# A change to a kernel

A Trainium2 kernel in raw Bass. Each change is traced through the code before it is run; then its result is given, and at the end why.

## The inputs

The reference program's inputs, by name, type and shape:

~~~text
x: float32 [12500, 256]
src: int32 [200000]
dst: int32 [200000]
edge_weight1: float32 [200000, 1]
L0_gnn_Wq: float32 [256, 256]
L0_gnn_Wk: float32 [256, 256]
L0_gnn_Wv: float32 [256, 256]
L0_gnn_Wp: float32 [256, 256]
L0_gnn_bp: float32 [256]
L0_gnn_ln1_g: float32 [256]
L0_gnn_ln1_b: float32 [256]
L0_gnn_ln2_g: float32 [256]
L0_gnn_ln2_b: float32 [256]
L0_gnn_W1: float32 [256, 1024]
L0_gnn_b1: float32 [1024]
L0_gnn_W2: float32 [1024, 256]
L0_gnn_b2: float32 [256]
L1_gnn_W_lin: float32 [256, 256]
L1_gnn_b_lin: float32 [256]
L1_gnn_W_gat: float32 [256, 256]
L1_gnn_attn_l: float32 [8, 32]
L1_gnn_attn_r: float32 [8, 32]
L1_gnn_gat_bias: float32 [256]
~~~

## The kernel

This version passes the check below. Parts that the changes do not touch are left out, as marked.

~~~python
from contextlib import ExitStack
import concourse.bass as bass
from concourse import mybir
F32 = mybir.dt.float32
I32 = mybir.dt.int32
ALU = mybir.AluOpType
ACT = mybir.ActivationFunctionType
AXX = mybir.AxisListType.X
P = 128
N, D, H, E = 12500, 256, 8, 200000
HD = D // H
FFN = 4 * D
FC = FFN // P
NT = -(-N // P)
NPAD = NT * P
SPAN = 2 * P
NSPAN = -(-E // SPAN)
ST = 8
CH = 2 * ST
RW = CH + 1
NB = -(-(NSPAN + NT) // ST)
NS = NB * ST
LC = -(-NSPAN // P)
HV = H * (HD + 1)
KVW = D + HV
FTW = HV + H
WIDTH = (KVW, FTW)
OHG = 10
EVS = 3
DIV = (1 << 16) // 20 + 1
BIG = 1.0e30
EPS = 1e-5
NOWHERE = 1 << 20
SLOTS = (20, 32)
LAND = (2, 4)
RLAG = (6, 10)
FR = 6
# ... lines 38 to 40 left out
    def __init__(self, eng, sem, per):
        self.eng, self.sem, self.per, self.k, self.n = eng, sem, per, 0, 0
    def start(self, n):
        self.k, self.n = 0, n
    def did(self, ins):
        ins.then_inc(self.sem, 1)
        self.k += 1
    def sync(self):
        self.eng.wait_ge(self.sem, self.n * self.per + self.k)
    def seq(self, ins):
        self.did(ins)
        self.sync()
    def end(self):
        assert self.k == self.per, (self.k, self.per)
class Blk:
    def __init__(self, n, layer):
        self.n, self.layer, self.c = n, layer, n + layer * NB
        self.par, self.half = n % 2, n // 2
        self.live = 0 <= n < NB
    def on(self, k):
        return Blk(self.n + k, self.layer)
def step_at(B, s):
    return B.on(s // ST), s % ST
def tiles(eng, turn):
    def at(t, quad, lap):
        turn(t, [(quad - k) % 4 for k in range(3)], [lap - (quad < k) for k in range(3)])
    for t in range(8):
        at(t, t % 4, t // 4)
    with eng.Fori(2, NT // 4) as i:
        for quad in range(4):
            at(4 * i + quad, quad, i)
    for t in range(NT // 4 * 4, NT + 2):
        at(t, t % 4, t // 4)
def m_turns(eng, turn):
    for t in range(6):
        turn(t)
    with eng.Fori(6, NT) as t:
        turn(t)
    for t in range(NT, NT + 4):
        turn(t)
def on(k, t):
    return not isinstance(t, int) or k <= t < NT + k
def wait(eng, sem, count):
    if isinstance(count, int) and count <= 0:
        return
    eng.wait_ge(sem, count)
def build(nc, x, last, edges, span_src, Wq, Wk, Wv, Wp, bp, g1, b1n, g2, b2n, W1, b1, W2, b2,
          Wl, bl, Wg, al, ar, gb, out):
    ctx = ExitStack()
    with ctx:
        def sb(name, shape, dt=F32):
            return ctx.enter_context(nc.sbuf_tensor(name, shape, dt))
        def sem(name):
            return ctx.enter_context(nc.semaphore(name))
        def dram(name, shape):
            return nc.dram_tensor(name, shape, F32, kind="Internal").ap()
        kv_tab = dram("kv_tab", (NPAD, KVW))
        q_tab = dram("q_tab", (NPAD, D))
        h_tab = dram("h_tab", (NPAD, D))
        ft_tab = dram("ft_tab", (NPAD, FTW))
# ... lines 101 to 121 left out
        GW = max(n * 2 * w for n, w in zip(SLOTS, WIDTH))
# ... lines 123 to 127 left out
        span_row = sb("span_row", [P, LC])
        qs = sb("qs", [P, ST, D])
        erq = sb("erq", [P, ST, H])
        oh = sb("oh", [P, OHG, 4, P])
# ... lines 132 to 143 left out
        S = sb("S", [P, P])
# ... lines 145 to 147 left out
        U = sb("U", [1, H * RW + 1])
        Y = sb("Y", [1, H * RW + 1])
# ... lines 150 to 153 left out
        rm = sb("rm", [P, 2, H])
        df = sb("df", [P, P])
        ex = sb("ex", [P, 2, P])
        bank = [ctx.enter_context(nc.psum_tensor(f"bank{i}", [P, 512], F32)) for i in range(8)]
        used = [0]
        def carve(n):
            a = used[0]
            used[0] += n
            assert used[0] <= GW
            return Gf[:, a:a + n]
        st = sb("st", [P, 4, 6])
        mv = sb("mv", [P, 4, 2])
        vr = sb("vr", [P, 8])
        w_v = carve(2 * D).rearrange("p (k n) -> p k n", k=2)
        w_kq = carve(4 * D).rearrange("p (k n) -> p k n", k=2)
        xts, hts, hTs, kvos, qos, qns = [[carve(w) for _ in range(4)] for w in (D, D, D, KVW, D, D)]
        recf = carve(LC * 6 * P)
        last_row = carve(LC * P).bitcast(I32)[0:1, :]
        free_row = slot_row[0:1, 0:NSPAN]
        slot_rows = (slot_row[32:33, :], tile_row[64:65, :])
        ready_rows = (tile_row[32:33, :], tile_row[96:97, :])
        rec = recf.rearrange("p (c f) -> p c f", c=LC)
        reci = recf.bitcast(I32).rearrange("p (c f) -> p c f", c=LC)
        used[0] = 0
        w_p = carve(2 * D).rearrange("p (k n) -> p k n", k=2)
        w_1 = carve(2 * FFN).rearrange("p (k n) -> p k n", k=2)
        w_2 = carve(FC * D).rearrange("p (k n) -> p k n", k=FC)
        w_lge = carve(2 * (D + 2 * H)).rearrange("p (k n) -> p k n", k=2)
        w_lt, blr, v_lge = carve(4 * P), carve(2 * P), carve(D + 2 * H)
        w_ge = carve(2 * (D + 2 * H)).rearrange("p (k n) -> p k n", k=2)
        v_bp, v_g1, v_b1n, v_g2, v_b2n, v_b2, v_al, v_ar, v_blr = [carve(D) for _ in range(9)]
        v_b1, v_bl = carve(FC), carve(2)
        xt, ht, xb, hb, h1b = [carve(D) for _ in range(5)]
        at_in, at, atT, den = carve(HV), carve(D), carve(D), carve(2 * H)
        y, y2, h1, h1T, gT = carve(D), carve(D), carve(D), carve(D), carve(FFN)
        z, z2, xm, h2, h2T, xmb = [carve(D) for _ in range(6)]
        fo, wtmp = carve(FTW), carve(D)
        used[0] = 0
        w_l = steps[:, 0:2 * D].rearrange("p (k n) -> p k n", k=2)
        v_gb = steps[:, 2 * D:3 * D]
        fin_h = [carve(D) for _ in range(FR)]
        fin_in, fin_xm = [[carve(w) for _ in range(FR)] for w in (HV, D)]
        fin_a, fin_b, fin_p, fin_o, fin_d = [[carve(w) for _ in range(3)] for w in (D, D, D, D, 2 * H)]
        ohs = [v[:, k * SPAN:(k + 1) * SPAN] for v in (oht[:, :, :, :].rearrange("p a k n -> p (a k n)"),
                                                       prod[:, :, :, :].rearrange("p a k n -> p (a k n)")) for k in range(4)]
        dloc, lk, bm = [v[:, :, :].rearrange("p (b s) k -> p b (s k)", s=ST) for v in (dlocs, lks, bms)]
        ohf = oh[:, :, :, :].rearrange("p a c n -> p (a c n)")
        accf = acc[:, :, :, :].rearrange("p a s n -> p (a s n)")
        cmp_ = [(ohf if c < 5 else accf)[:, (c % 5) * NS:(c % 5 + 1) * NS] for c in range(LC)]
        dsts = accf[:, 2 * NS:4 * NS].bitcast(I32).rearrange("p (u k) -> p u k", k=2)
        mtv = accf[:, 2 * NS:4 * NS].rearrange("p (u k) -> p u k", k=2)
        prevs = lks[:, :, :].bitcast(I32)
        span_of = absd[:, :, :, :].rearrange("p a k n -> p (a k n)")[:, 0:NS]
        sel = qs[:, 0:LC, :]
        cmpe = [ev[:, :, :, :].rearrange("p a k n -> p (a k n)")[:, c * NT:(c + 1) * NT] for c in range(LC)]
        S_ = {}
        for name in """const_made gather_free stats_made setup_loaded path_dve path_pe w_loaded
            q_x0 q_x1 q_x2 q_x3 q_dve q_rstd q_relu q_tr q_hT q_mm q_ka q_st0 q_st1 q_st2 q_st3 q_vq
            rec_ld rec_f slots sel_made x_mm x_cp fields mask_made er_made tables span_rdy rows_rdy
            m_w m_wge m_acc m_h m_x m_dve0 m_dve1 m_dve2 m_var1 m_var2 m_var3 m_rs1 m_rs2 m_rs3
            m_tr0 m_tr1 m_tr2 m_cp0 m_cp1 m_cp2 m_mm0 m_mm1 m_mm2 m_w1 m_gelu f_tr f_cp f_mm f_w
            m_sxm m_sh2 m_sft m_rdacc m_fo m_xmb f_lin m_xb m_hb m_h1b f_in0 f_in1 f_in2 f_in3 f_in4 f_in5 f_max f_rec f_att f_bias f_lr f_out f_st0 f_st1 f_st2""".split():
            S_[name] = sem(name)
        E_ = {}
        for name in """arep_made pat ats_made ohd oh_made oht_tr
            oht_cp oh0_made qexp prodd redd sadd smade s_tr scan_a rows_mm rows_cp row carried xy_cp cols_mm scan_b rx_made
            r_exp r_mm rm_made m_tr dmade ex_made ev_made agg accd resc init0 init1""".split():
            E_[name] = sem(name)
        qld = [sem(f"qld{s}") for s in range(ST)]
        acs = [[sem(f"acs{layer}{p}") for p in range(2)] for layer in range(2)]
        gat = [[sem(f"gat{p}_{s}") for s in range(ST)] for p in range(2)]
        def gathered(layer, m):
            return 32 * (m // (2 * ST) + 1 + layer * len(range(m % (2 * ST), NSPAN, 2 * ST)))
        def ohs_made(B, s):
            return 4 * NB + B.n * ST + s + 1
        def onehot(B, s):
            return oh[:, (B.c * 4 + s // 2) % OHG, 2 * (s % 2):2 * (s % 2) + 2, :]
        def weighed(B, s):
            return ev[:, (B.c * ST + s) % EVS, :, :]
        def sums_bank(B, s):
            return bank[(4, 5, 1)[(B.c * ST + s) % 3]][:, 0:HV]
        ROW = 3
        M0, M1, M2 = 2, 5, 8
        QN = 3
        block = ctx.enter_context(nc.Block())
        def hc(ap):
            return ap.rearrange("p (h c) -> p h c", h=H)
        def hv(ap):
            return ap.rearrange("p (h w) -> p h w", h=H)
        @block.sync
        def _(sp):
            sp.dma_start(last_i[:, :], last.rearrange("(p c) -> p c", c=LC)).then_inc(S_["setup_loaded"], 16)
            sp.dma_start(last_row, last.rearrange("(o n) -> o n", o=1)).then_inc(S_["setup_loaded"], 16)
            for w, src in ((w_v, Wv), (w_kq[:, :, 0:D], Wk), (w_kq[:, :, D:2 * D], Wq)):
                sp.dma_start(w, src.rearrange("(k p) n -> p k n", p=P)).then_inc(S_["w_loaded"], 16)
            for c in range(LC):
                sp.dma_start(reci[:, c, :], edges[c * P:(c + 1) * P, :]).then_inc(S_["rec_ld"], 16)
            sp.dma_start(srcs[:, :, :].rearrange("p m k -> p (m k)"), span_src).then_inc(S_["m_w"], 16)
            def q_load(t, k):
                wait(sp, S_["q_dve"], QN * (t - 3))
                sp.dma_start(xts[k], x[bass.ds(t * P, P), :]).then_inc(S_[f"q_x{k}"], 16)
            def q_store(t, k):
                sp.wait_ge(S_["q_relu"], t + 1)
                sp.dma_start(h_tab[bass.ds(t * P, P), :], hts[k]).then_inc(S_[f"q_st{k}"], 16)
                sp.wait_ge(S_["q_vq"], t + 1)
                sp.wait_ge(S_["q_ka"], 2 * t + 2)
                sp.dma_start(kv_tab[bass.ds(t * P, P), :], kvos[k]).then_inc(S_[f"q_st{k}"], 16)
                sp.dma_start(q_tab[bass.ds(t * P, P), :], qos[k]).then_inc(S_[f"q_st{k}"], 16)
            def q_turn(t, k):
                if not isinstance(t, int) or t + 3 < NT:
                    q_load(t + 3, (k + 3) % 4)
                if not isinstance(t, int) or t >= 2:
                    q_store(t - 2, (k + 2) % 4)
            for t in range(3):
                q_load(t, t)
            for t in range(4):
                q_turn(t, t)
            sp.wait_ge(S_["rec_f"], LC)
            sp.dma_start(dst_tab[SPAN:].rearrange("(c p n) -> p c n", c=LC, p=P),
                         rec[:, :, 0:SPAN]).then_inc(S_["rec_ld"], 16)
            with sp.Fori(1, (NT - 3) // 4) as i:
                for k in range(4):
                    q_turn(4 * i + k, k)
            for t in range((NT - 3) // 4 * 4, NT + 2):
                q_turn(t, t % 4)
            for k in range(4):
                sp.wait_ge(S_[f"q_st{k}"], 48 * len(range(k, NT, 4)))
            sp.wait_ge(S_["path_dve"], 1)
            def q_rows(B, s):
                t = sp.value_load(tile_row[0:1, bass.ds(B.n * ST + s, 1)], min_val=0, max_val=NT - 1)
                wait(sp, E_["qexp"], (B.c - 1) * ST + s + 1)
                sp.dma_start(qs[:, s, :], q_tab[bass.ds(t * P, P), :]).then_inc(qld[s], 16)
            def spans_of(layer, b):
                base = layer * (NSPAN + 1)
                return nc.values_load_multi_w_load_instructions(
                    ready_rows[layer][:, b * ST:(b + 1) * ST], engines=[mybir.EngineType.SP], min_val=base + 1,
                    max_val=base + NSPAN + 1)[1]
            def landed(n):
                sp.wait_ge(S_["span_rdy"], n)
                sp.sem_inc(S_["rows_rdy"], 1)
            def q_phase():
                sp.wait_ge(S_["tables"], 8)
                for u in range(NS + RLAG[0]):
                    if u < NS:
                        q_rows(Blk(u // ST, 0), u % ST)
                    v = u - RLAG[0]
                    if v >= 0:
                        if v % ST == 0:
                            n = spans_of(0, v // ST)
                        landed(n[v % ST])
                for par in range(2):
                    sp.wait_ge(acs[0][par], 32 * (NB // 2))
            q_phase()
            for w, src in ((w_p, Wp), (w_1, W1), (w_2, W2), (w_l, Wl), (w_ge[:, :, 0:D], Wg)):
                sp.dma_start(w, src.rearrange("(k p) n -> p k n", p=P)).then_inc(S_["m_w"], 16)
            for v, src in ((v_bp, bp), (v_g1, g1), (v_b1n, b1n), (v_g2, g2), (v_b2n, b2n), (v_b2, b2),
                           (v_al, al), (v_ar, ar), (v_blr, bl), (v_gb, gb)):
                sp.dma_start(v, src.partition_broadcast(P)).then_inc(S_["m_w"], 16)
            for v, src in ((v_b1, b1), (v_bl, bl)):
                sp.dma_start(v, src.rearrange("(c p) -> p c", p=P),
                             allow_slow_non_contiguous=True).then_inc(S_["m_w"], 16)
            def m_turn(t):
                if not isinstance(t, int) or t < NT:
                    wait(sp, S_["m_rdacc"], t)
                    e = sp.value_load(endstep[0:1, bass.ds(t, 1)], min_val=0, max_val=NS * P - 4 * P + 3)
                    sp.dma_start(at_in, sums[bass.ds(e, P, step=4), :]).then_inc(S_["m_acc"], 16)
                    wait(sp, S_["m_hb"], t)
                    sp.dma_start(ht, h_tab[bass.ds(t * P, P), :]).then_inc(S_["m_h"], 16)
                if not isinstance(t, int) or 2 <= t <= NT + 1:
                    wait(sp, S_["m_xb"], t - 2)
                    sp.dma_start(xt, x[bass.ds((t - 2) * P, P), :]).then_inc(S_["m_x"], 16)
                if not isinstance(t, int) or t >= 4:
                    u = t - 4
                    sp.wait_ge(S_["m_cp2"], u + 1)
                    sp.dma_start(h2t_tab[bass.ds(u * P, P), :], h2T).then_inc(S_["m_sh2"], 16)
                    sp.wait_ge(S_["m_xmb"], u + 1)
                    sp.dma_start(xm_tab[bass.ds(u * P, P), :], xmb).then_inc(S_["m_sxm"], 16)
                    sp.wait_ge(S_["m_fo"], 3 * u + 3)
                    sp.dma_start(ft_tab[bass.ds(u * P, P), :], fo).then_inc(S_["m_sft"], 16)
            m_turns(sp, m_turn)
            sp.wait_ge(S_["m_sxm"], 16 * NT)
            sp.wait_ge(S_["m_sh2"], 16 * NT)
            sp.wait_ge(S_["m_sft"], 16 * NT)
            def dst_rows(B, s, n):
                p, r = step_at(B, s - ST)
                if p.live:
                    sp.wait_ge(E_["oht_cp"], ohs_made(p, r))
                sp.dma_start(qs[:, s, :], dst_tab[bass.ds(n * SPAN, SPAN)].partition_broadcast(P)).then_inc(qld[s], 16)
            def span_rows(b):
                return nc.values_load_multi_w_load_instructions(
                    ready_rows[0][:, b * ST:(b + 1) * ST], engines=[mybir.EngineType.SP], min_val=1, max_val=NSPAN + 1,
                    skip_runtime_bounds_check_because="a step's span is one of the spans or the one after them")[1]
            sp.wait_ge(S_["rec_ld"], 16 * (LC + 1))
            for u in range(NS + RLAG[1]):
                if u < NS:
                    if u % ST == 0:
                        at = span_rows(u // ST)
                    dst_rows(Blk(u // ST, 1), u % ST, at[u % ST])
                v = u - RLAG[1]
                if v >= 0:
                    if v % ST == 0:
                        n = spans_of(1, v // ST)
                    landed(n[v % ST])
            for par in range(2):
                sp.wait_ge(acs[1][par], 32 * (NB // 2))
            def f_load(t):
                k = t % FR
                wait(sp, S_["f_att"], t - FR + 1)
                e = sp.value_load(endstep[0:1, bass.ds(t, 1)], min_val=0, max_val=NS * P - 4 * P + 3)
                sp.dma_start(fin_in[k], sums[bass.ds(e, P, step=4), :]).then_inc(S_[f"f_in{k}"], 16)
            for t in range(NT):
                f_load(t)
# ... lines 366 to 368 left out
        def _(pool):
# ... lines 370 to 384 left out
            def rstd(k, ready, n, done):
                pool.wait_ge(ready, n + 1)
                pool.tensor_tensor(vr[:, 2 * k + 1:2 * k + 2], vr[:, 2 * k:2 * k + 1], mhalf[:, :],
                                   ALU.pow).then_inc(done, 1)
# ... lines 389 to 391 left out
            def gathers(layer):
                tab = (kv_tab, ft_tab)[layer]
                for m in range(NSPAN + LAND[layer]):
                    if m < NSPAN:
                        old = m - SLOTS[layer]
                        if old >= 0:
                            if old % ST == 0:
                                free = nc.values_load_multi_w_load_instructions(
                                    free_row[0:1, old:min(old + ST, NSPAN)], engines=[mybir.EngineType.Pool],
                                    min_val=layer * NS + 1, max_val=layer * NS + NS)[1]
                            pool.wait_ge(E_["ev_made"], free[old % ST])
                            pool.sem_inc(S_["gather_free"], 1)
                        elif m == 0:
                            pool.sem_inc(S_["gather_free"], 1)
                        for k in range(2):
                            pool.indirect_dma_start(
                                out=rows[layer][:, m % SLOTS[layer], k, :], out_offset=None, in_=tab,
                                in_offset=bass.IndirectOffsetOnAxis(ap=srcs[:, m, k:k + 1], axis=0),
                            ).then_inc(gat[m // ST % 2][m % ST], 16)
                    n = m - LAND[layer]
# ... lines 412 to 454 left out
        def _(act):
            def copy(o, i_, s):
                act.activation(o, i_, ACT.Copy).then_inc(s, 1)
# ... lines 458 to 460 left out
                if not isinstance(t, int) or t < NT:
                    act.wait_ge(S_["q_dve"], QN * (t + 1))
                    wait(act, S_[f"q_st{a}"], 48 * laps[0])
                    act.activation(hts[a], qns[a], ACT.Relu).then_inc(S_["q_relu"], 1)
                if not isinstance(t, int) or 1 <= t <= NT:
                    act.wait_ge(S_["q_tr"], t)
                    wait(act, S_["q_mm"], t - 4)
                    copy(hTs[b], bank[b % 2][:, 0:D], S_["q_hT"])
                if not isinstance(t, int) or t >= 2:
                    act.wait_ge(S_["q_mm"], t - 1)
                    wait(act, S_[f"q_st{c}"], 48 * laps[2])
                    copy(kvos[c][:, 0:D], bank[2 + c % 2][:, 0:D], S_["q_ka"])
                    act.activation(qos[c], bank[2 + c % 2][:, D:2 * D], ACT.Copy,
                                   scale=float(HD) ** -0.5).then_inc(S_["q_ka"], 1)
                if isinstance(t, int) and t < 6:
                    step_records(t)
            def step_records(e):
                o = (dsts, prevs, bms)[e // 2]
                act.wait_ge(S_["x_mm"], e + 1)
                copy(o[:, 0:512, e % 2], bank[6][:, :], S_["x_cp"])
                copy(o[:, 512:NS, e % 2], bank[7][:, 0:NS - 512], S_["x_cp"])
            for c in range(LC):
                act.wait_ge(S_["rec_ld"], 16 * LC)
                copy(rec[:, c, 0:4 * P], reci[:, c, 0:4 * P], S_["rec_f"])
            tiles(act, q_turn)
            def distances(B, g):
                for k in range(4):
                    act.activation(absd[:, g % 2, k, :], lane[:, :], ACT.Abs, scale=-1.0,
                                   bias=dloc[:, B.n, 4 * g + k:4 * g + k + 1]).then_inc(E_["ohd"], 1)
            def onehots(B, g):
                act.wait_ge(E_["ohd"], 16 * B.c + 4 * g + 4)
                wait(act, E_["agg"], B.c * ST + 2 * g + 2 - 2 * OHG)
                act.activation(oh[:, (B.c * 4 + g) % OHG, :, :].rearrange("p c n -> p (c n)"),
                               absd[:, g % 2, :, :].rearrange("p c n -> p (c n)"), ACT.Relu, scale=-1.0,
                               bias=ones[:, 0:1]).then_inc(E_["oh_made"], 1)
            def turned(B, g):
                act.wait_ge(E_["oht_tr"], B.c * 4 + g + 1)
                if g == 2:
                    act.wait_ge(E_["oh0_made"], 2 * B.c + 2)
                copy(oht[:, g % 2, :, :].rearrange("p c n -> p (c n)"), bank[0][:, :], E_["oht_cp"])
            def first_node(B):
                act.wait_ge(E_["oht_cp"], ohs_made(B, 0) if B.layer else B.c * 4 + 1)
                copy(oh0[:, B.par, 0:1], oht[:, 0, 0, 0:1], E_["oh0_made"])
                act.activation(oh0[:, B.par, 1:2], oht[:, 0, 0, 0:1], ACT.Identity, scale=-1.0,
                               bias=ones[:, 0:1]).then_inc(E_["oh0_made"], 1)
            def link_rows(B):
                act.activation(hc(arep[:, :]), lk[:, B.n, :].unsqueeze(1).to_broadcast([P, H, CH]), ACT.Copy,
                               scale=-BIG).then_inc(E_["arep_made"], 1)
            def factors(B):
                act.wait_ge(E_["r_mm"], B.c + 1)
                act.wait_ge(E_["oh0_made"], 2 * B.c + 2)
                act.activation(rm[:, B.par, :], bank[7][:, 392:392 + H], ACT.Identity, scale=oh0[:, B.par, 0:1],
                               bias=oh0[:, B.par, 1:2]).then_inc(E_["rm_made"], 1)
            def carried(B):
                copy(wlf[0:1, 1, 0:H * RW].rearrange("p (h c) -> p h c", c=RW)[:, :, 0],
                     U[0:1, 0:H * RW].rearrange("p (h c) -> p h c", c=RW)[:, :, CH], E_["carried"])
            def links(B):
                act.wait_ge(E_["pat"], B.c + 1)
                act.activation(ats[:, 0:P], bank[7][:, 0:P], ACT.Copy,
                               accum_out=wa[:, 0:1]).then_inc(E_["ats_made"], 1)
            def row_values(B):
                act.wait_ge(E_["rows_mm"], B.c + 1)
                copy(wlf[0:1, :, 1:].rearrange("p q (h c) -> p q h c", c=RW)[:, :, :, 0:CH],
                     bank[7][0:1, 0:3 * P].rearrange("p (q h c) -> p q h c", q=3, c=CH), E_["rows_cp"])
            def entering(B):
                act.wait_ge(E_["row"], ROW * B.c + 2)
                copy(xy[0:1, 0, :].rearrange("p (h c) -> p h c", c=CH),
                     U[0:1, 0:H * RW].rearrange("p (h c) -> p h c", c=RW)[:, :, 0:CH], E_["xy_cp"])
                copy(xy[0:1, 1, :].rearrange("p (h c) -> p h c", c=CH),
                     Y[0:1, 1:].rearrange("p (h c) -> p h c", c=RW)[:, :, 1:RW], E_["xy_cp"])
            def rescale(B):
                act.wait_ge(E_["row"], ROW * B.c + 3)
                act.activation(rx[:, :], ct[:, :], ACT.Relu).then_inc(E_["rx_made"], 1)
                act.wait_ge(E_["rx_made"], B.c + 1)
                act.activation(rexp[:, :], rx[:, :], ACT.Exp, scale=-1.0).then_inc(E_["r_exp"], 1)
            def weights(B):
                act.wait_ge(E_["dmade"], B.c + 1)
                act.activation(ex[:, B.par, :], df[:, :], ACT.Exp).then_inc(E_["ex_made"], 1)
            def sum_store(layer, B, h):
                act.wait_ge(E_["accd"], B.c * ST + 4 * h + 4)
                r = (2 * B.n + h) * 4 * P
                act.dma_start(sums[r:r + 4 * P, :].rearrange("(p j) w -> p j w", j=4),
                              acc[:, B.par, 4 * h:4 * h + 4, :]).then_inc(acs[layer][B.par], 16)
            def er_rows(B, s):
                v = act.value_load(tile_row[0:1, bass.ds(B.n * ST + s, 1)], min_val=0, max_val=NT - 1)
                act.wait_ge(E_["qexp"], (B.c - 1) * ST + s + 1)
                copy(erq[:, s, :], er_all[:, bass.ds(v * H, H)], S_["er_made"])
            def edge_phase(layer):
                def turn(B):
                    A = B.on(-1)
                    for s in range(ST):
                        if s == 1 and A.live:
                            row_values(A)
                        if s == 2 and A.live:
                            rescale(A)
                        if s == 4 and A.live:
                            factors(A)
                        if s == 4 and B.live:
                            link_rows(B)
                        if s == 6 and B.live:
                            links(B)
                            if B.on(1).live:
                                first_node(B.on(1))
                        if s % 2 == 0:
                            C, r = step_at(B, s + 4)
                            if C.live and layer == 0:
                                turned(C, r // 2)
                            C, r = step_at(B, s + 6)
                            if C.live:
                                distances(C, r // 2)
                        else:
                            C, r = step_at(B, s + 5)
                            if C.live:
                                onehots(C, r // 2)
                        C, r = step_at(B, s - 15)
                        if C.live and r % 4 == 3:
                            sum_store(layer, C, r // 4)
                        if layer == 1:
                            C, r = step_at(B, s + 4)
                            if C.live:
                                er_rows(C, r)
                        if s == 1 and A.live:
                            entering(A)
                            carried(A)
                        if s == 3 and A.live:
                            weights(A)
                z = Blk(0, layer)
                if layer == 1:
                    for s in range(4):
                        er_rows(z, s)
                for g in range(3):
                    distances(z, g)
                    onehots(z, g)
                for g in range(2 if layer == 0 else 0):
                    turned(z, g)
                first_node(z)
                for b in range(NB + 2):
                    turn(Blk(b, layer))
            act.wait_ge(S_["fields"], 5)
            edge_phase(0)
            act.wait_ge(S_["m_w"], 16 * 18)
            def m_turn(t):
                if on(2, t):
                    act.wait_ge(S_["m_tr1"], t - 1)
                    copy(h1T, bank[4][:, 0:D], S_["m_cp1"])
                if on(2, t):
                    u = t - 2
                    for f in range(FC):
                        if f % 4 == 0:
                            act.wait_ge(S_["m_w1"], 2 * u + f // 4 + 1)
                        act.activation(gT[:, f * P:(f + 1) * P], bank[2 + f // 4][:, (f % 4) * P:(f % 4 + 1) * P],
                                       ACT.Gelu, bias=v_b1[:, f:f + 1]).then_inc(S_["m_gelu"], 1)
                if on(0, t):
                    act.wait_ge(S_["m_tr0"], t + 1)
                    copy(atT, bank[4][:, 0:D], S_["m_cp0"])
# ... lines 616 to 623 left out
            def folded():
                for c in range(2):
                    act.activation(blr[:, c * P:(c + 1) * P], ones[:, :], ACT.Copy,
                                   scale=v_bl[:, c:c + 1]).then_inc(S_["f_cp"], 1)
                act.wait_ge(S_["f_tr"], 1)
                copy(w_lt, bank[6][:, :], S_["f_cp"])
                act.wait_ge(S_["f_mm"], 1)
                for b, w in ((5, w_lge[:, 0, :]), (7, w_lge[:, 1, :]), (3, v_lge)):
                    copy(w, bank[b][:, 0:D + 2 * H], S_["f_w"])
# ... lines 633 to 647 left out
        def _(pe):
            def mm(o, a, r, first=True, end=True):
                return nc.tensor.matmul(o, a, r, start=first, stop=end)
            def tr(o, i_):
                return nc.tensor.transpose(o, i_, ident[:, :])
            pe.wait_ge(S_["const_made"], 8)
            pe.wait_ge(S_["path_pe"], 2 * LC)
# ... lines 655 to 680 left out
            def step_records(e):
                if e == 0:
                    pe.wait_ge(S_["rec_f"], LC)
                    pe.wait_ge(S_["sel_made"], LC)
                wait(pe, S_["x_cp"], 2 * e)
                for j in range(LC):
                    w = min(P, NS - j * P)
                    o = bank[6 + j // 4][:, j % 4 * P:j % 4 * P + w]
                    if j:
                        mm(o, rec[:, j - 1, e * P:(e + 1) * P], sel[:, j - 1, P:P + w], True, False)
                    m = mm(o, rec[:, j, e * P:(e + 1) * P], sel[:, j, 0:w], j == 0, True)
                m.then_inc(S_["x_mm"], 1)
            tiles(pe, q_turn)
            def turns(B, g):
                pe.wait_ge(E_["oh_made"], B.c * 4 + g + 1)
                wait(pe, E_["oht_cp"], B.c * 4 + g)
                for k in range(4):
                    m = tr(bank[0][:, k * P:(k + 1) * P], oh[:, (B.c * 4 + g) % OHG, k, :])
                m.then_inc(E_["oht_tr"], 1)
            def spread(layer, B, s):
# ... lines 701 to 704 left out
                if layer == 0:
                    pe.wait_ge(qld[s], 16 * (B.n + 1))
                else:
                    pe.wait_ge(S_["er_made"], B.n * ST + s + 1)
                if layer == 0:
                    wait(pe, E_["prodd"], B.c * ST + s - 1)
                else:
                    p, r = step_at(B, s - 2)
                    wait(pe, E_["sadd"], 9 * p.n + r + 1)
                for k in range(2):
                    if layer == 0:
                        m = mm(bank[2 + s % 2][:, k * D:(k + 1) * D], oht[:, (s // 2) % 2, 2 * (s % 2) + k, :], qs[:, s, :])
                    else:
                        m = mm(bank[2 + s % 2][:, k * H:(k + 1) * H], ohs[s][:, k * P:(k + 1) * P], erq[:, s, :])
                m.then_inc(E_["qexp"], 1)
            def agg(B, s):
                pe.wait_ge(E_["ev_made"], B.c * ST + s + 1)
                o = sums_bank(B, s)
                mm(o, onehot(B, s)[:, 0, :], weighed(B, s)[:, 0, :], True, False)
                mm(o, onehot(B, s)[:, 1, :], weighed(B, s)[:, 1, :], False, True).then_inc(E_["agg"], 1)
            def scores_turned(B):
                pe.wait_ge(E_["smade"], B.c + 1)
                tr(bank[6][:, 1:P + 1], S[:, :]).then_inc(E_["s_tr"], 1)
            def row_values(B):
                pe.wait_ge(E_["scan_a"], 2 * B.c + 2)
                for q, v in enumerate((wa[:, 0:1], scan1[:, P - 1:P], scan2[:, 0:1])):
                    m = tr(bank[7][0:1, q * P:(q + 1) * P], v)
                m.then_inc(E_["rows_mm"], 1)
            def columns(B):
                pe.wait_ge(E_["xy_cp"], 2 * B.c + 2)
                nc.tensor.transpose(bank[7][:, 384:385], xy[0:1, 0, :], ident[0:1, 0:1])
                nc.tensor.transpose(bank[7][:, 385:386], xy[0:1, 1, :], ident[0:1, 0:1]).then_inc(E_["cols_mm"], 1)
            def maxima_turned(B):
                pe.wait_ge(E_["scan_b"], 2 * B.c + 2)
                tr(bank[6][:, 2 * P:3 * P], scan2[:, 1:P + 1]).then_inc(E_["m_tr"], 1)
            def rescale(B):
                pe.wait_ge(E_["r_exp"], B.c + 1)
                mm(bank[7][:, 392:392 + H], ones[0:1, :], rexp[0:1, :]).then_inc(E_["r_mm"], 1)
            def links_turned(B):
                pe.wait_ge(E_["arep_made"], B.c + 1)
                tr(bank[7][:, 0:P], arep[:, :]).then_inc(E_["pat"], 1)
            def edge_phase(layer):
                def turn(B):
                    A = B.on(-1)
# ... lines 749 to 771 left out
                z = Blk(0, layer)
                for g in range(2 if layer == 0 else 0):
                    turns(z, g)
                for s in range(2):
# ... lines 776 to 781 left out
                def turned(b, at_, src, done):
                    tr(bank[b][:, at_:at_ + P], src[:, 0:P])
                    tr(bank[b][:, at_ + P:at_ + D], src[:, P:D]).then_inc(done, 1)
                def product(o, a, w, done):
                    for c in range(2):
                        m = mm(o, a[:, c * P:(c + 1) * P], w[:, c, :], c == 0, c == 1)
                    m.then_inc(done, 1)
# ... lines 789 to 824 left out
            def folded(product):
                for j in range(2):
                    for i in range(2):
                        m = tr(bank[6][:, (2 * j + i) * P:(2 * j + i + 1) * P], w_l[:, i, j * P:(j + 1) * P])
                m.then_inc(S_["f_tr"], 1)
                pe.wait_ge(S_["f_cp"], 3)
                pe.wait_ge(S_["m_wge"], 1)
                for i, b in ((0, 5), (1, 7)):
                    for j in range(2):
                        mm(bank[b][:, 0:D + 2 * H], w_lt[:, (2 * j + i) * P:(2 * j + i + 1) * P], w_ge[:, j, :],
                           j == 0, j == 1)
                product(bank[3][:, 0:D + 2 * H], blr, w_ge, S_["f_mm"])
# ... lines 837 to 847 left out
        def _(dve):
            V = nc.vector
            dve.wait_ge(S_["const_made"], 8)
            dve.wait_ge(S_["setup_loaded"], 32)
            def fresh(ch):
                ch.did(V.memset(wlf[:, :, :], -BIG))
                ch.did(V.memset(bank[6][:, 0:1], -BIG))
                ch.seq(V.memset(acc[:, 1, ST - 1, :], 0.0))
# ... lines 856 to 909 left out
            def fields(k):
                if k == 0:
                    dve.wait_ge(S_["x_cp"], 12)
                    V.tensor_tensor(lks[:, :, :], dsts, prevs, ALU.not_equal).then_inc(S_["fields"], 1)
                    V.scalar_tensor_tensor(dlocs[:, :, :], tile_of[:, :].unsqueeze(2).to_broadcast([P, NS, 2]), -float(P),
                                           dsts, ALU.mult, ALU.add).then_inc(S_["fields"], 1)
                else:
                    dve.wait_ge(S_["fields"], k + 1)
                if k == 0:
# ... lines 919 to 951 left out
            def masks():
                V.tensor_scalar(free_row, free_row, float(NS), None, ALU.add).then_inc(S_["tables"], 1)
                V.scalar_tensor_tensor(bms[:, :, :], dlocs[:, :, :], -float(P - 1), dlocs[:, :, :],
                                       ALU.add, ALU.mult).then_inc(S_["mask_made"], 1)
                dve.wait_ge(S_["mask_made"], 1)
                V.tensor_scalar(bms[:, :, :], bms[:, :, :], 0.0, -BIG, ALU.is_gt, ALU.mult).then_inc(S_["mask_made"], 1)
            tiles(dve, q_turn)
            def slots(layer, u):
                return nc.values_load_multi_w_load_instructions(
                    slot_rows[layer][:, u:u + ST], engines=[mybir.EngineType.DVE], min_val=0,
                    max_val=(SLOTS[layer] - 1) * 2 * WIDTH[layer],
                    skip_runtime_bounds_check_because="one of the slots of the ring")[1]
            def step_rows(layer, at):
                return Gf[:, bass.ds(at, 2 * WIDTH[layer])].rearrange("p (c w) -> p c w", c=2)
            def product(B, s, at):
                u = B.c * ST + s
                dve.wait_ge(S_["rows_rdy"], u + 1)
                dve.wait_ge(E_["qexp"], u + 1)
                V.tensor_tensor(prod[:, s % 2, :, :], step_rows(0, at)[:, :, 0:D],
                                bank[2 + s % 2][:, :].rearrange("p (k n) -> p k n", k=2),
                                ALU.mult).then_inc(E_["prodd"], 1)
            def reduce(B, s):
                dve.wait_ge(E_["prodd"], B.c * ST + s + 1)
                V.tensor_reduce(hc(sred[:, :])[:, :, 2 * s:2 * s + 2].rearrange("p h c -> p c h"),
                                prod[:, s % 2, :, :].rearrange("p k (h w) -> p k h w", h=H), AXX,
                                ALU.add).then_inc(E_["redd"], 1)
            def scores(layer, B):
                if layer == 0:
                    dve.wait_ge(E_["redd"], B.c * ST + ST)
                else:
                    dve.wait_ge(E_["sadd"], 9 * B.n + 9)
                V.tensor_tensor(hc(S[:, :]), hc((sred, slk)[layer][:, :]),
                                bm[:, B.n, :].unsqueeze(1).to_broadcast([P, H, CH]),
                                ALU.add).then_inc(E_["smade"], 1)
            def el_er(B, s, at):
                dve.wait_ge(S_["rows_rdy"], B.c * ST + s + 1)
                dve.wait_ge(E_["qexp"], B.c * ST + s + 1)
                V.tensor_tensor(hc(sred[:, :])[:, :, 2 * s:2 * s + 2], step_rows(1, at)[:, :, HV:FTW].rearrange("p c h -> p h c"),
                                bank[2 + s % 2][:, 0:2 * H].rearrange("p (c h) -> p h c", h=H),
                                ALU.add).then_inc(E_["sadd"], 1)
            def members(B, s):
                dve.wait_ge(qld[s], 16 * (NB + B.n + 1))
                p, r = step_at(B, s - ST)
                if p.live:
                    dve.wait_ge(E_["qexp"], p.c * ST + r + 1)
                    if s == 0:
                        dve.wait_ge(E_["oh0_made"], 2 * p.c + 2)
                V.tensor_scalar(ohs[s], qs[:, s, :], tile_of[:, B.n * ST + s:B.n * ST + s + 1], None,
                                ALU.is_equal).then_inc(E_["oht_cp"], 1)
            def leaky(B):
                dve.wait_ge(E_["sadd"], 9 * B.n + 8)
                V.scalar_tensor_tensor(slk[:, :], sred[:, :], 0.2, sred[:, :],
                                       ALU.mult, ALU.max).then_inc(E_["sadd"], 1)
            def chunk_scans(B):
                dve.wait_ge(E_["s_tr"], B.c + 1)
                dve.wait_ge(E_["ats_made"], B.c + 1)
                V.tensor_tensor_scan(scan1[:, :], ats[:, 0:P], bank[6][:, 1:P + 1], -BIG,
                                     ALU.add, ALU.max).then_inc(E_["scan_a"], 1)
                V.tensor_tensor_scan(scan2[:, P::-1], ats[:, P::-1], bank[6][:, P::-1], -BIG,
                                     ALU.add, ALU.max).then_inc(E_["scan_a"], 1)
            def row_scans(B):
                r = Chain(dve, E_["row"], ROW)
                r.start(B.c)
                dve.wait_ge(E_["rows_cp"], B.c + 1)
                w_, l_, f_ = [wlf[0:1, q, :] for q in range(3)]
                n = H * RW
                r.did(V.tensor_tensor_scan(U[0:1, 0:n], w_[:, 0:n], l_[:, 0:n], -BIG, ALU.add, ALU.max))
                r.seq(V.tensor_tensor_scan(Y[0:1, n:0:-1], w_[:, n:0:-1], f_[:, n:0:-1], -BIG,
                                           ALU.add, ALU.max))
                u_ = U[0:1, 0:n].rearrange("p (h c) -> p h c", c=RW)
                y_ = Y[0:1, 1:].rearrange("p (h c) -> p h c", c=RW)
                r.did(V.tensor_tensor(ct[:, :], y_[:, :, 0], u_[:, :, 0], ALU.subtract))
                r.end()
            def whole_scans(B):
                dve.wait_ge(E_["cols_mm"], B.c + 1)
                V.tensor_tensor_scan(scan1[:, :], ats[:, 0:P], bank[6][:, 1:P + 1], bank[7][:, 384:385],
                                     ALU.add, ALU.max).then_inc(E_["scan_b"], 1)
                dve.wait_ge(E_["scan_b"], 2 * B.c + 1)
                V.tensor_tensor_scan(scan2[:, P:0:-1], ats[:, P:0:-1], scan1[:, P - 1::-1],
                                     bank[7][:, 385:386], ALU.add, ALU.max).then_inc(E_["scan_b"], 1)
            def below_maximum(B):
                dve.wait_ge(E_["m_tr"], B.c + 1)
                V.tensor_tensor(df[:, :], S[:, :], bank[6][:, 2 * P:3 * P],
                                ALU.subtract).then_inc(E_["dmade"], 1)
            def rescaled(B):
                dve.wait_ge(E_["rm_made"], B.c + 1)
                if B.n:
                    dve.wait_ge(E_["accd"], B.c * ST)
                V.tensor_tensor(hv(accr[:, :]), hv(acc[:, 1 - B.par, ST - 1, :]),
                                rm[:, B.par, :].unsqueeze(2).to_broadcast([P, H, HD + 1]),
                                ALU.mult).then_inc(E_["resc"], 1)
            def weigh(layer, B, s, at):
                if s == 0:
                    dve.wait_ge(E_["ex_made"], B.c + 1)
                val = step_rows(0, at)[:, :, KVW - HV:KVW] if layer == 0 else step_rows(1, at)[:, :, 0:HV]
                V.tensor_tensor(weighed(B, s).rearrange("p k (h w) -> p k h w", h=H),
                                val.rearrange("p k (h w) -> p k h w", h=H),
                                hc(ex[:, B.par, :])[:, :, 2 * s:2 * s + 2].rearrange("p h k -> p k h")
                                .unsqueeze(3).to_broadcast([P, 2, H, HD + 1]),
                                ALU.mult).then_inc(E_["ev_made"], 1)
            def add(layer, B, s):
                dve.wait_ge(E_["agg"], B.c * ST + s + 1)
                if s:
                    prev = acc[:, B.par, s - 1, :]
                    dve.wait_ge(E_["accd"], B.c * ST + s)
                else:
                    prev = accr[:, :]
                    dve.wait_ge(E_["resc"], B.c + 1)
                    wait(dve, acs[layer][B.par], 32 * B.half)
                V.scalar_tensor_tensor(acc[:, B.par, s, :], prev, same[:, B.n * ST + s:B.n * ST + s + 1], sums_bank(B, s),
                                       ALU.mult, ALU.add).then_inc(E_["accd"], 1)
            def edge_phase(layer):
                at = {}
                def turn(B):
                    A = B.on(-1)
                    for s in range(ST):
                        V_, v = step_at(B, s - 12)
                        W_, w = step_at(B, s - 14)
                        if B.live:
                            if layer == 0:
                                product(B, s, at[B.n][s])
                            else:
                                el_er(B, s, at[B.n][s])
                        C, r = step_at(B, s + 6)
                        if layer == 1 and C.live:
                            members(C, r)
                        if s == 3 and A.live:
                            below_maximum(A)
                        if s == 6 and A.live:
                            rescaled(A)
                        if V_.live:
                            weigh(layer, V_, v, at[V_.n][v])
                        if s == 5 and B.on(1).live:
                            at.pop(B.n - 2, None)
                            at[B.n + 1] = slots(layer, (B.n + 1) * ST)
                        if s == 0 and A.live:
                            chunk_scans(A)
                        if s == 2 and A.live:
                            whole_scans(A)
                        if B.live:
                            if layer == 0:
                                reduce(B, s)
                            elif s == 7:
                                leaky(B)
                        if s == 1 and A.live:
                            row_scans(A)
                        if W_.live:
                            add(layer, W_, w)
                        if s == 7 and B.live:
                            scores(layer, B)
                at[0] = slots(layer, 0)
                if layer == 1:
                    for s in range(6):
                        members(Blk(0, 1), s)
                for b in range(NB + 2):
                    turn(Blk(b, layer))
            fresh(c0)
            dve.wait_ge(S_["fields"], 5)
            dve.wait_ge(S_["tables"], 8)
            edge_phase(0)
            dve.wait_ge(S_["m_w"], 16 * 18)
            c1 = Chain(dve, E_["init1"], 99)
            c1.start(0)
            c1.seq(V.memset(fo[:, 0:HV], 1.0))
            def attention():
                for c in range(2):
                    for k, v in enumerate((v_al, v_ar)):
                        c1.seq(V.tensor_tensor(wtmp, w_ge[:, c, 0:D], v, ALU.mult))
                        c1.seq(V.tensor_reduce(w_ge[:, c, D + k * H:D + (k + 1) * H], hv(wtmp), AXX, ALU.add))
                dve.sem_inc(S_["m_wge"], 1)
            def stats(ch, k, src):
                ch.seq(V.bn_stats(st[:, k, :], src))
                dve.sem_inc(S_["stats_made"], 1)
                ch.seq(V.bn_aggr(mv[:, k, :], st[:, k, :]))
                V.tensor_scalar(vr[:, 2 * k:2 * k + 1], mv[:, k, 1:2], EPS, None, ALU.add).then_inc(S_[f"m_var{k}"], 1)
            def centre(ch, k, src, g, dst):
                ch.seq(V.scalar_tensor_tensor(dst, src, mv[:, k, 0:1], g, ALU.subtract, ALU.mult))
            def scale(ch, k, src, b, dst, n):
                dve.wait_ge(S_[f"m_rs{k}"], n + 1)
                ch.seq(V.scalar_tensor_tensor(dst, src, vr[:, 2 * k + 1:2 * k + 2], b, ALU.mult, ALU.add))
            def m_turn(t):
# ... lines 1133 to 1152 left out
                if on(4, t):
# ... lines 1154 to 1157 left out
                    V.tensor_tensor(fo[:, HV:FTW], bank[7][:, D:D + H], v_lge[:, D:D + H],
                                    ALU.add).then_inc(S_["m_fo"], 1)
                    V.tensor_tensor(er_all[:, bass.ds((t - 4) * H, H)], bank[7][:, D + H:D + 2 * H],
                                    v_lge[:, D + H:D + 2 * H], ALU.add).then_inc(S_["m_fo"], 1)
                if on(3, t):
# ... lines 1163 to 1220 left out
_W = ["L0_gnn_Wq", "L0_gnn_Wk", "L0_gnn_Wv", "L0_gnn_Wp", "L0_gnn_bp", "L0_gnn_ln1_g", "L0_gnn_ln1_b",
      "L0_gnn_ln2_g", "L0_gnn_ln2_b", "L0_gnn_W1", "L0_gnn_b1", "L0_gnn_W2", "L0_gnn_b2",
      "L1_gnn_W_lin", "L1_gnn_b_lin", "L1_gnn_W_gat", "L1_gnn_attn_l", "L1_gnn_attn_r", "L1_gnn_gat_bias"]
def kernel(**inputs):
# ... lines 1225 to 1239 left out
    arrays = {"x": x, "last": last, "edges": np.ascontiguousarray(edges.reshape(LC * P, -1)),
              "span_src": np.ascontiguousarray(span_src.reshape(P, -1))}
    arrays.update({n: a[n].reshape(-1) if a[n].shape == (H, HD) else a[n] for n in _W})
    nc = bacc.Bacc("TRN2", target_bir_lowering=False, num_devices=1)
    args = [nc.dram_tensor(f"in_{n}", v.shape, mybir.dt.from_np(v.dtype), kind="ExternalInput").ap()
            for n, v in arrays.items()]
    o = nc.dram_tensor("out_0", (N, D), F32, kind="ExternalOutput").ap()
    build(nc, *args, o)
    r = run(nc, [{f"in_{n}": v for n, v in arrays.items()}], core_ids=[0])
    return r.results[0]["out_0"]
~~~

## The check

Each version is built for the chip and then run in the instruction-level simulator with its race detector on. The run must end, and the outputs must be finite and agree with the reference within bounds. A version can fail by a data race, a semaphore race, a deadlock, NaN or inf, wrong values, a read of memory that it has not written, or a refusal by the build. The simulator fills memory that was never written with NaN and refuses most reads of bytes that still belong to an earlier tile. The race detector takes semaphore waits and drains, with what follows from them, as order. Queue order serves between TensorE's matmuls and transposes, except in the row-tile case below; on another engine it does not order a compute instruction's write after an earlier compute instruction's read, whatever the distance. It also counts as data races, when nothing orders them, two engines on one PSUM bank and 32-partition quadrant, reads included; two matmuls from different row tiles of one tiling mode into one bank and quadrant; and two Pool instructions in which different Q7 cores both read or both write the same 16 partitions, the cores being counted from each operand's start partition. A wait on an engine's compute instruction covers its earlier compute instructions. Most reads of SBUF or PSUM bytes last written under another tensor's name are refused, padding included.

## Change 1, to the kernel above

~~~diff
--- before.py
+++ after.py
@@ -282,7 +282,7 @@
             def q_rows(B, s):
                 t = sp.value_load(tile_row[0:1, bass.ds(B.n * ST + s, 1)], min_val=0, max_val=NT - 1)
                 wait(sp, E_["qexp"], (B.c - 1) * ST + s + 1)
-                sp.dma_start(qs[:, s, :], q_tab[bass.ds(t * P, P), :]).then_inc(qld[s], 16)
+                sp.dma_start(qs[:, s, :], q_tab[bass.ds(t * P, P), :], cond=(t > 0)).then_inc(qld[s], 16)
             def spans_of(layer, b):
                 base = layer * (NSPAN + 1)
                 return nc.values_load_multi_w_load_instructions(
~~~

### Trace

1. The diff has one hunk, in `q_rows` on the SP queue. `sp.dma_start(qs[:, s, :], q_tab[...], cond=(t > 0)).then_inc(qld[s], 16)` now depends on the loaded register value `t`. It touches `qs` slot s, the reads of `q_tab`, and semaphore `qld[s]`. No shape, bank, wait or allocation changes.

2. Constants. NT = ceil(12500/128) = 98 and NSPAN = ceil(200000/256) = 782. NB = ceil(880/8) = 110, so NS = 880. LC = ceil(782/128) = 7 and ST = 8.

3. When is `t` zero? `t` comes from `tile_row[0:1, bass.ds(B.n * ST + s, 1)]` with `min_val=0, max_val=NT - 1`, so 0 names node tile 0, a real tile. The store `q_tab[bass.ds(t * P, P), :]` in `q_store` runs for t = 0 as for the others. The lines that fill `tile_row` are left out. Steps pair a 256-edge span with a node tile, as `dlocs` (`dsts` minus `tile_of` times P) shows. At 16 edges per node on average, tile 0 holds about 2048 edges, so it takes about eight or nine steps: 0 to 7, perhaps 8. Those are all, or nearly all, of the first turn's slots.

4. Who waits for the skipped load? In `spread`, `pe.wait_ge(qld[s], 16 * (B.n + 1))` for layer 0. For B.n = 0 that needs 16, and for B.n = 109 it needs 1760. Layer 1 continues in `members`: `dve.wait_ge(qld[s], 16 * (NB + B.n + 1))`, from 1776. Those counts hold only if every `q_rows` call raises its semaphore by 16, including a call whose condition is false. If a false condition withheld the increment, PE would stop at the first `spread` with qld[0] at 0. SP itself runs ahead until `wait(sp, E_["qexp"], (B.c - 1) * ST + s + 1)` with B.c = 1 asks for 1, and it would also stop. The Trainium skill does not say what a predicated DMA does to its semaphore. A predicated copy that drops its data while its completion still counts lets the waits pass, so the data must be tested next.

5. What does PE read if the waits pass? `mm(bank[2 + s % 2][:, k * D:(k + 1) * D], oht[...], qs[:, s, :])` reads all 256 columns of slot s on 128 partitions. In the first turn no earlier layer-0 load has filled that slot, as `q_rows` is its only DMA writer before layer 1 (`dst_rows` comes later).

6. Could an earlier write cover it? `sel = qs[:, 0:LC, :]` aliases slots 0 to 6 under the same tensor name. Its filling lines are left out, but `sel[:, j, 0:w]` and `sel[:, j - 1, P:P + w]` are read by `step_records`, so slots 0 to 6 hold at least selection data. For step 0 that would be finite data standing in for queries, which is wrong but not unwritten. The alias stops at slot 6, because LC = 7.

7. Slot 7, step 7. No printed line writes `qs[:, 7, :]` before `q_rows(Blk(0, 0), 7)`. By step 3 this step belongs to tile 0 unless tile 0 has no more than 1792 edges, well below the mean. With the copy suppressed, slot 7 is still the simulator's NaN fill when PE executes `spread` for s = 7. That matmul reads never-written SBUF before any output is stored. Earlier steps 0 to 6 only carry bad finite values, which the comparison sees at the end.

8. Would the bad rows be harmless? `product` multiplies the expansion by the gathered keys, then `reduce` puts the sum in `sred`, and `scores` adds `bm`, in layer 0 the edge bias plus a mask of 0 or -BIG. Real edges of tile 0 have mask 0, so their scores need the real queries. The mask does not hide the missing load.

9. Later trips. For a middle turn, B.n = 55, tile indices are well above 0, so the load executes and the reuse guard waits for `qexp` (55 − 1)·8 + s + 1. For the last turn, B.n = 109, tile values are given by left-out lines; if a padding step named tile 0, the slot would hold an older load of finite data. No ordering changes there: a skipped write adds no access.

10. Is the new operand legal to build? `t` is an SP register value and the DMA is issued from SP, the engine that loaded it. No printed line rules out a comparison there, though the builder's acceptance and the predicate's completion rule remain the uncertain points.

11. Weighing. Tile 0's queries are never loaded. With completion still counted, the first certain fault met is the PE read of unwritten `qs` slot 7 in the first turn, ahead of the wrong values from slots 0 to 6. With completion withheld, PE would hang on `qld[0]`, which ranks second. A read of memory never written is the forecast.

Verdict before the run: it reads memory that it has not written, or goes out of bounds (chance of passing: 3 in 100).

### Result

The version read memory that it had not written, or went out of bounds.

~~~text
RuntimeError: Attempt to read data for sbuf tensor qs (id: 30) accessed memory that's partially uninitialized
~~~

## Why change 1 failed

Another version passed the same check. Against the failing version:

~~~diff
--- before.py
+++ after.py
@@ -228,6 +228,8 @@
             return 4 * NB + B.n * ST + s + 1
         def onehot(B, s):
             return oh[:, (B.c * 4 + s // 2) % OHG, 2 * (s % 2):2 * (s % 2) + 2, :]
+        def softmax_weights(B):
+            return bank[0][:, 0:P] if B.layer == 1 else ex[:, B.par, :]
         def weighed(B, s):
             return ev[:, (B.c * ST + s) % EVS, :, :]
         def sums_bank(B, s):
@@ -282,7 +284,7 @@
             def q_rows(B, s):
                 t = sp.value_load(tile_row[0:1, bass.ds(B.n * ST + s, 1)], min_val=0, max_val=NT - 1)
                 wait(sp, E_["qexp"], (B.c - 1) * ST + s + 1)
-                sp.dma_start(qs[:, s, :], q_tab[bass.ds(t * P, P), :], cond=(t > 0)).then_inc(qld[s], 16)
+                sp.dma_start(qs[:, s, :], q_tab[bass.ds(t * P, P), :]).then_inc(qld[s], 16)
             def spans_of(layer, b):
                 base = layer * (NSPAN + 1)
                 return nc.values_load_multi_w_load_instructions(
@@ -535,7 +537,9 @@
                 act.activation(rexp[:, :], rx[:, :], ACT.Exp, scale=-1.0).then_inc(E_["r_exp"], 1)
             def weights(B):
                 act.wait_ge(E_["dmade"], B.c + 1)
-                act.activation(ex[:, B.par, :], df[:, :], ACT.Exp).then_inc(E_["ex_made"], 1)
+                if B.layer == 1:
+                    act.wait_ge(E_["ev_made"], B.c * ST)
+                act.activation(softmax_weights(B), df[:, :], ACT.Exp).then_inc(E_["ex_made"], 1)
             def sum_store(layer, B, h):
                 act.wait_ge(E_["accd"], B.c * ST + 4 * h + 4)
                 r = (2 * B.n + h) * 4 * P
@@ -1046,7 +1050,7 @@
                 val = step_rows(0, at)[:, :, KVW - HV:KVW] if layer == 0 else step_rows(1, at)[:, :, 0:HV]
                 V.tensor_tensor(weighed(B, s).rearrange("p k (h w) -> p k h w", h=H),
                                 val.rearrange("p k (h w) -> p k h w", h=H),
-                                hc(ex[:, B.par, :])[:, :, 2 * s:2 * s + 2].rearrange("p h k -> p k h")
+                                hc(softmax_weights(B))[:, :, 2 * s:2 * s + 2].rearrange("p h k -> p k h")
                                 .unsqueeze(3).to_broadcast([P, 2, H, HD + 1]),
                                 ALU.mult).then_inc(E_["ev_made"], 1)
             def add(layer, B, s):
~~~

The cause is `cond=(t > 0)` on the load in `q_rows`. `t` is the node tile that `tile_row` names for a step, and 0 is a real tile (`min_val=0`). For a step of tile 0 the copy into `qs[:, s, :]` is dropped. The run got as far as a read of `qs`, so it is likely that the skipped load still raised `qld[s]` by 16; otherwise PE would have stayed at `pe.wait_ge(qld[s], 16 * (B.n + 1))`.

PE then executes `mm(..., qs[:, s, :])` in `spread`. No other printed DMA writes these slots before this. The alias `sel = qs[:, 0:LC, :]` covers slots 0 to 6 only, and its writers are left out. The message says "partially uninitialized" and names `qs`, not the slot or the reader; a slot never loaded or only partly filled in the first turn is likely.

The rule comes from the message: a read of uninitialized SBUF bytes such as this one is refused. The repair's load without `cond` removes the fault and cures it, since tile 0's queries are needed. Its other hunks move the layer-1 softmax weights to `bank[0]` and do not bear on this read.

A chip would be harmed too: by the code, tile 0's steps would multiply keys by whatever the slot held, giving wrong scores (not run).

The trace in hindsight. The forecast was right. Steps 4 to 7 decided it: the count waits pass, the data is absent, and `sel` ends at slot 6. Recounted: NT = 98, NSPAN = 782, NB = 110, NS = 880, LC = 7, waits 16 to 1760, then 1776; 128 nodes at 16 edges give 2048, eight spans.

Step 3 rested on an average and on `tile_row` lines left out. Step 7's choice of slot 7 rests on that; the message does not name the slot, and a slot `sel` fills only in part would fail earlier. Step 6's "at least selection data" also rests on unseen writers. Step 7's claim that steps 0 to 6 carry only finite values is not supported: with NS = 880, `step_records` reads only columns 0 to 111 of slot 6 and 0 to 239 of slot 5, while `spread` reads all 256.

The result settles step 10: the build accepted `cond`. It also makes step 4's hang unlikely. The lesser fault that step 11 names, wrong values from slots never loaded with queries, is absent in the passing version, which loads always.

To carry over. When a load gains a condition, check which valid index the condition excludes, whether the consumer's semaphore wait still passes, and what bytes the consumer then reads on the first use of each slot.
